# A change to a kernel

A Trainium2 kernel in raw Bass. Each change is traced through the code before it is run; then its result is given, and at the end why.

## The inputs

From the reference program:

~~~python
kernel_name = 'mk_decoder_postln_d1_seqx_r8_bb0b5a'
~~~

The reference program's inputs, by name, type and shape:

~~~text
x: float32 [16, 128, 128]
ctx_1024: float32 [16, 128, 128]
L0_attn_Wq: float32 [128, 128]
L0_attn_bq: float32 [128]
L0_attn_Wk: float32 [128, 128]
L0_attn_bk: float32 [128]
L0_attn_Wv: float32 [128, 128]
L0_attn_bv: float32 [128]
L0_attn_Wo: float32 [128, 128]
L0_attn_bo: float32 [128]
L0_attn_Weq: float32 [128, 128]
L0_attn_beq: float32 [128]
L0_attn_Wek: float32 [128, 128]
L0_attn_bek: float32 [128]
L0_attn_amp_w: float32 [16, 128]
L0_attn_amp_b: float32 [16]
L0_attn_ph_w: float32 [16, 128]
L0_attn_ph_b: float32 [16]
L0_attn_mix_w: float32 [16, 8, 8]
L0_attn_mix_b: float32 [16, 8]
L0_attn_ln_g: float32 [128]
L0_attn_ln_b: float32 [128]
L0_xattn_Wq: float32 [128, 128]
L0_xattn_bq: float32 [128]
L0_xattn_Wk: float32 [128, 128]
L0_xattn_bk: float32 [128]
L0_xattn_Wv: float32 [128, 128]
L0_xattn_bv: float32 [128]
L0_xattn_Wo: float32 [128, 128]
L0_xattn_bo: float32 [128]
L0_ffn_gate_w: float32 [16, 128]
L0_ffn_w1: float32 [16, 128, 64]
L0_ffn_w3: float32 [16, 128, 64]
L0_ffn_w2: float32 [16, 64, 128]
~~~

## The kernel

This version passes the check below. Parts that the changes do not touch are left out, as marked.

~~~python
import math
from contextlib import ExitStack
import concourse.bass as bass
from concourse import mybir
F32 = mybir.dt.float32
BF16 = mybir.dt.bfloat16
U8 = mybir.dt.uint8
ACT = mybir.ActivationFunctionType
ALU = mybir.AluOpType
AX = mybir.AxisListType
NB = 16
S = 128
D = 128
H = 16
HD = D // H
NE = 16
INTER = 64
TOPK = 4
EPS = 1e-5
SCALE = 1.0 / math.sqrt(HD)
ENT = 0.5
DECAY = 0.1
SUP = 0.3
GH = 4
NG = H // GH
Q_PART = (0, 0, 0, 1, 1, 2)
K_PART = (0, 1, 2, 0, 1, 0)
NP = len(Q_PART)
R1 = NP * 2 * HD
R2 = NP * HD
KC = NE * INTER // 128
TC = 512
NCH = NB * S // TC
WQ, WEQ, WK, WEK, WV, WO, XQ, XK, XV, XO = range(10)
VSZ = 2 * D + 2 * H
class Batch:
    def __init__(self, pair, par):
        self.pair, self.par = pair, par
        self.n = pair * 2 + par
    def back(self, lag):
        p = self.par - lag
        return Batch(self.pair + p // 2, p % 2)
    @property
    def live(self):
        return not isinstance(self.n, int) or 0 <= self.n < NB
def unit_back(b, g, lag):
    q = g - lag
    return b.back(-(q // NG)), q % NG
def build(nc, a, k, out):
    with ExitStack() as ctx:
        def sb(name, shape, dt=F32):
            return ctx.enter_context(nc.sbuf_tensor(name, shape, dt))
        def sem(name):
            return ctx.enter_context(nc.semaphore(name))
# ... lines 55 to 73 left out
        wo_t = sb("wo_t", [128, D])
# ... lines 75 to 104 left out
        stk = [sb(f"stk{p}", [128, 2, H, 2, S], BF16) for p in range(2)]
        stk2 = [stk[p][:].rearrange("p a h u t -> p a (h u t)")[:, :, 0:H * S].rearrange("p a (h t) -> p a h t", t=S)
                for p in range(2)]
        scr1 = [nc.dram_tensor(f"parts1_{p}", (2, 3, 2, 128, 2, S), BF16, kind="Internal").ap() for p in range(2)]
        scr2 = [nc.dram_tensor(f"parts2_{p}", (2, 3, 128, S), BF16, kind="Internal").ap() for p in range(2)]
        vmix = [sb(f"vmix{p}", [128, H, 2, HD]) for p in range(2)]
        mixa = sb("mixa", [128, D])
        mixb = sb("mixb", [128, D])
# ... lines 113 to 143 left out
        bank = [ctx.enter_context(nc.psum_tensor(f"bank{i}", [128, 512], F32)) for i in range(8)]
# ... lines 145 to 162 left out
        class Layer:
            def __init__(self, n, kinds, rows, spills):
# ... lines 165 to 172 left out
                self.rest = sem(f"rest{n}")
                self.mid = sem(f"mid{n}")
                self.low = sem(f"low{n}")
                self.spilled = sem(f"spilled{n}")
                self.stacked = [sem(f"stacked{n}{p}") for p in range(2)]
                self.scores = sem(f"scores{n}")
                self.picked = sem(f"picked{n}")
# ... lines 180 to 196 left out
        L1, L2 = Layer(1, slice(0, 3), R1, 3), Layer(2, slice(0, 1), R2, 1)
        rezeroed = sem("rezeroed")
        TAIL1, TAIL2 = 10, 5
# ... lines 200 to 220 left out
        FT = 10
        PE_QK, PE_BIAS, PE_W, PE_MIX, PE_SUP, PE_C, PE_VSZ = 1, 2, 5, 6, 10, 10, 14
        PE_V2 = PE_VSZ + NB
        PE_X = (3, 7, 8, 9)
        DV_STK0, DV_BIAS, DV_QK, DV_COLS, DV_MIX, DV_SUP, DV_WALL = 2, 5, 9, 13, 14, 27, 31
        DV_END = DV_WALL + NB + 6
        X_BANK, C_BANK, V_BANK = (4, 5, 7, 4), (5, 7, 4, 5), (7, 4, 5, 7)
# ... lines 228 to 230 left out
        def _(sp):
            sp.dma_start(ident[:], k["ident"]).then_inc(in_const, 16)
            def load_x(c, done):
                sp.dma_start(x_tok[:, 4 * c:4 * c + 4, :],
                             a["x"][4 * c:4 * c + 4].rearrange("b t d -> t b d")).then_inc(done, 16)
# ... lines 236 to 243 left out
            for c in range(4):
                sp.dma_start(c_tok[:, 4 * c:4 * c + 4, :],
                             a["ctx_1024"][4 * c:4 * c + 4].rearrange("b t d -> t b d")).then_inc(in_c, 16)
            sp.dma_start(sel_f[:], k["sel"].rearrange("p (c m) -> p c m", c=KC)).then_inc(in_ffn, 16)
            sp.dma_start(w1[:].rearrange("p (e i) -> p e i", e=NE),
                         a["L0_ffn_w1"].rearrange("e h i -> h e i")).then_inc(in_ffn, 16)
            sp.dma_start(w3[:].rearrange("p (e i) -> p e i", e=NE),
                         a["L0_ffn_w3"].rearrange("e h i -> h e i")).then_inc(in_ffn, 16)
            sp.dma_start(w2[:], a["L0_ffn_w2"].rearrange("(c e) i h -> (e i) c h", e=2)).then_inc(in_ffn, 16)
            def spill(L, b):
                sp.wait_ge(L.low, b.n + 1)
                plain = parts[b.par][:, :, :, 0, :].rearrange("p a c t -> p (a c) t")
                if L is L1:
                    to = scr1[b.par].rearrange("a c k p u t -> k p (a c) u t")
                    for tri in range(2):
                        sp.dma_start(to[0, :, :, tri, :], plain).then_inc(L.spilled, 16)
                    sp.dma_start(to[1], parts[b.par][:, :, :, 1:3, :].rearrange("p a c u t -> p (a c) u t")
                                 ).then_inc(L.spilled, 16)
                else:
                    sp.dma_start(scr2[b.par].rearrange("a c p t -> p (a c) t"), plain).then_inc(L.spilled, 16)
            def stack(L, b):
                sp.wait_ge(L.spilled, (b.n + 1) * L.spill_step)
                if not isinstance(b.n, int) or b.n >= 2:
                    sp.wait_ge(L.scores, NG * b.n - NG)
                if L is L1:
                    src = scr1[b.par].rearrange("a c k (f h) u t -> a c (k f) (h u t)", h=H)
                    dst = stk[b.par][:].rearrange("p a h u t -> p a (h u t)")
                else:
                    src = scr2[b.par].rearrange("a c (f h) t -> a c f (h t)", h=H)
                    dst = stk2[b.par].rearrange("p a h t -> p a (h t)")
                n = L.rows // NP
                for at, reps in ((0, 3), (3, 2), (5, 1)):
                    part = Q_PART[at]
                    sp.dma_start(dst[at * n:(at + reps) * n, 0, :],
                                 src[0, part].unsqueeze(0).broadcast_to([reps, n, src.shape[3]])
                                 ).then_inc(L.stacked[b.par], 16)
                    sp.dma_start(dst[at * n:(at + reps) * n, 1, :], src[1, 0:reps]
                                 ).then_inc(L.stacked[b.par], 16)
            def attention(L):
                def pair(p):
                    for par in range(2):
                        spill(L, Batch(p, par))
                        if L is L2 and isinstance(p, int):
                            sp.wait_ge(rezeroed, par + 1)
                        stack(L, Batch(p, par))
                pair(0)
                with sp.Fori(1, NB // 2) as p:
                    pair(p)
            sp.wait_ge(dve_set, DV_STK0)
            attention(L1)
            attention(L2)
            with sp.Fori(0, NCH) as c:
                sp.wait_ge(ftail, c * FT + FT)
                sp.dma_start(out[bass.ds(c * 4, 4)].rearrange("b t d -> t b d"), fout[:]).then_inc(stored, 16)
            sp.wait_ge(stored, 16 * NCH)
        @block.gpsimd
        def _(pool):
            def rows(dst, src):
                n = src.shape[0]
                pool.dma_start(dst, src.unsqueeze(0).broadcast_to([128, n])).then_inc(in_rows, 16)
            for r, n in enumerate(("L0_attn_bq", "L0_attn_beq", "L0_attn_bk", "L0_attn_bek", "L0_xattn_bq",
                                   "L0_xattn_bk", "L0_attn_bv")):
# ... lines 306 to 316 left out
            for p in range(2):
                pool.memset(vmix[p][:, :, 1, :], 1.0)
            def remainder(L, b):
                pool.wait_ge(L.high, b.n + 1)
                if not isinstance(b.n, int) or b.n >= 1:
                    pool.wait_ge(L.low, b.n)
                pool.tensor_tensor(rest[:, :, L.kinds, :], pf[:, :, L.kinds, :], parts[b.par][:, :, 0, L.kinds, :],
                                   ALU.subtract).then_inc(L.rest, 1)
            def lowest(L, b):
                pool.wait_ge(L.mid, b.n + 1)
                if not isinstance(b.n, int) or b.n >= 2:
                    pool.wait_ge(L.stacked[b.par], b.pair * L.stack_step)
                with nc.allow_low_precision(reason="the third of three parts"):
                    pool.tensor_tensor(parts[b.par][:, :, 2, L.kinds, :], rest[:, :, L.kinds, :],
                                       parts[b.par][:, :, 1, L.kinds, :], ALU.subtract).then_inc(L.low, 1)
            def mix_values(b):
                if isinstance(b.n, int) and b.n == 0:
                    pool.wait_ge(gate_step, 12)
                if not isinstance(b.n, int) or b.n >= 2:
                    pool.wait_ge(L1.pv, NG * b.n - NG)
                row = vsz[:, bass.ds(b.n, 1), :].rearrange("p b n -> p (b n)")
                val = row[:, 0:D]
                sup = row[:, D:2 * D].rearrange("p (h f) -> p h f", f=HD)
                c1 = coef[:, 0, bass.ds(b.n, 1), :].rearrange("p b h -> p (b h)").unsqueeze(2)
                c2 = coef[:, 1, bass.ds(b.n, 1), :].rearrange("p b h -> p (b h)").unsqueeze(2)
                ma = mixa[:].rearrange("p (h f) -> p h f", f=HD)
                mb = mixb[:].rearrange("p (h f) -> p h f", f=HD)
                pool.tensor_tensor(ma, sup, c1.broadcast_to([128, H, HD]), ALU.mult).then_inc(L1.v_step, 1)
                pool.tensor_tensor(mb[:, :, 1:HD], sup[:, :, 0:HD - 1], c2.broadcast_to([128, H, HD - 1]),
                                   ALU.mult).then_inc(L1.v_step, 1)
                pool.tensor_tensor(mb[:, :, 0:1], sup[:, :, HD - 1:HD], c2, ALU.mult).then_inc(L1.v_step, 1)
                pool.wait_ge(L1.v_step, b.n * 4 + 3)
                pool.tensor_tensor(mixc[:], mixa[:], mixb[:], ALU.add).then_inc(L1.v_step, 1)
                pool.wait_ge(L1.v_step, b.n * 4 + 4)
                pool.tensor_tensor(vmix[b.par][:, :, 0, :], mixc[:].rearrange("p (h f) -> p h f", f=HD),
                                   val.rearrange("p (h f) -> p h f", f=HD), ALU.add).then_inc(L1.v_ready, 1)
            def power(L, b, which, step, per, steps):
                pool.wait_ge(L.tail, b.n * steps + step)
                pool.tensor_tensor(rstd[:, which:which + 1], veps[:, which:which + 1], minus_half[:, 0:1],
                                   ALU.pow).then_inc(L.rstd, 1)
            def pair1(p):
                for par in range(2):
                    b = Batch(p, par)
                    ahead = b.back(-2)
                    if ahead.live:
                        remainder(L1, ahead)
                    if b.back(3).live:
                        power(L1, b.back(3), 0, 4, 2, TAIL1)
                    if ahead.live:
                        lowest(L1, ahead)
                    if b.back(3).live:
                        power(L1, b.back(3), 1, 9, 2, TAIL1)
                    if b.live:
                        mix_values(b)
            pair1(-1)
            pool.wait_ge(in_rows, 9 * 16)
            pool.wait_ge(in_x0, 16)
            pool.wait_ge(in_x, 3 * 16)
# ... lines 375 to 377 left out
                               ALU.add).then_inc(pool_set, 1)
            pair1(0)
            pair1(1)
            with pool.Fori(2, 7) as p:
                pair1(p)
            pair1(7)
            def residual_bias(lo, hi):
                pool.wait_ge(L1.tail, hi * TAIL1)
                pool.tensor_tensor(xb_all[:, lo:hi, :], x1[:, lo:hi, :],
                                   bo2[:].unsqueeze(1).broadcast_to([128, hi - lo, D]), ALU.add).then_inc(xb2, 1)
# ... lines 388 to 391 left out
            pair1(8)
            remainder(L2, Batch(0, 1))
            lowest(L2, Batch(0, 1))
            residual_bias(8, 12)
            pair1(9)
            residual_bias(12, NB)
            def values2(b):
                if isinstance(b.n, int) and b.n < 2:
                    pool.wait_ge(L1.pv, NG * NB)
                else:
                    pool.wait_ge(L2.pv, NG * b.n - NG)
                pool.tensor_copy(vmix[b.par][:, :, 0, :],
                                 v2_all[:, bass.ds(b.n, 1), :].rearrange("p b (h f) -> p (b h) f", f=HD)
                                 ).then_inc(L2.v_ready, 1)
            def pair2(p):
                for par in range(2):
                    b = Batch(p, par)
                    ahead = b.back(-2)
                    if ahead.live:
                        remainder(L2, ahead)
                        lowest(L2, ahead)
                    if b.back(1).live:
                        values2(b.back(1))
                    if b.back(3).live:
                        power(L2, b.back(3), 0, 4, 1, TAIL2)
            pair2(0)
            pair2(1)
            with pool.Fori(2, 7) as p:
                pair2(p)
            pair2(7)
            pair2(8)
            pair2(9)
            with pool.Fori(0, NCH) as c:
# ... lines 425 to 427 left out
        def _(pe):
            def project(L, b, decayed):
                if not isinstance(b.n, int) or b.n >= 1:
                    pe.wait_ge(L.proj_ev, b.n * 2)
                    if decayed:
                        pe.wait_ge(L.ent_ev, b.n * 2)
                xt = x_t[:, bass.ds(b.n * S, S)]
                if decayed:
                    for side in range(2):
                        for ent in range(2):
                            m = pe.matmul(bank[6][:, 256 * side + 128 * ent:256 * side + 128 * ent + 128],
                                          wqk1[:, side, ent, :, :].rearrange("p f h -> p (f h)"),
                                          xt, start=True, stop=True)
                else:
                    pe.matmul(bank[6][:, 0:128], xw_t[:, 0, :], xt, start=True, stop=True)
                    m = pe.matmul(bank[6][:, 128:256], xw_t[:, 1, :], c_t[:, bass.ds(b.n * S, S)],
                                  start=True, stop=True)
                m.then_inc(L.proj_done, 1)
            def score(L, b, g, decayed):
                u = b.n * NG + g
                if g == 0:
                    pe.wait_ge(L.stacked[b.par], b.pair * L.stack_step + L.stack_step)
                if not isinstance(u, int) or u >= 2:
                    pe.wait_ge(L.exped, u - 1)
                ops = stk[b.par][:, :, :, 0, :] if decayed else stk2[b.par]
                for j in range(GH):
                    m = pe.matmul(bank[g % 2][:, 128 * j:128 * j + 128], ops[:, 0, GH * g + j, :],
                                  ops[:, 1, GH * g + j, :], start=(j == 0), stop=True,
                                  skip_group_check=True)
                if decayed:
                    if not isinstance(u, int) or u >= 1:
                        pe.wait_ge(L.picked, u)
                    for j in range(GH):
                        m = pe.matmul(bank[2][:, 128 * j:128 * j + 128], stk[b.par][:, 0, GH * g + j, 1, :],
                                      stk[b.par][:, 1, GH * g + j, 1, :], start=True, stop=True)
                m.then_inc(L.scores, 1)
            def subtract_max(L, b, g):
                u = b.n * NG + g
                pe.wait_ge(L.maxed, u + 1)
                pe.matmul(bank[g % 2][:].rearrange("p (h t) -> p h t", h=GH), neg_ident[:],
                          shift[:, g % 2, :].unsqueeze(2).broadcast_to([128, GH, S]),
                          start=False, stop=True, skip_group_check=True).then_inc(L.shifted, 1)
            def turn(L, b, g):
                u = b.n * NG + g
                pe.wait_ge(L.exped, u + 1)
                if not isinstance(u, int) or u >= 1:
                    pe.wait_ge(L.turned_ev, u)
                for j in range(GH):
                    t = pe.transpose(bank[3][:, 128 * j:128 * j + 128], prob[g % 2][:, j, :], ident[:])
                t.then_inc(L.turned, 1)
# ... lines 478 to 489 left out
            def to_tokens(L, b, steps, read):
                pe.wait_ge(L.pv_ev, b.n + 1)
                if not isinstance(b.n, int) or b.n >= 1:
                    pe.wait_ge(L.tail, b.n * steps - steps + read)
                for g in range(NG):
                    t = pe.transpose(bank[7][:, 128 * g:128 * g + 128], pvs[:, g, :], ident[:])
                t.then_inc(L.o_tok, 1)
            def turn_out(L, b):
                pe.wait_ge(L.normed, b.n + 1)
                pe.transpose(bank[7][:, 0:128], attn_o[:], ident[:]).then_inc(L.o_t, 1)
            def out_product(L, b, w):
                pe.wait_ge(L.o_t_ev, b.n + 1)
                pe.matmul(bank[7][:, 128:256], attn_ot[:], w, start=True, stop=True).then_inc(L.o_out, 1)
            def pair(L, p, decayed, w, steps):
                for par in range(2):
                    bb = Batch(p, par)
                    for g in range(NG):
                        if g == 0 and bb.back(-2).live:
                            project(L, bb.back(-2), decayed)
                        b = bb.back(1)
                        if b.live:
                            score(L, b, g, decayed)
                        for lag, stage in ((1, subtract_max), (2, turn), (3, weigh)):
                            ub, ug = unit_back(b, g, lag)
                            if ub.live:
                                stage(L, ub, ug)
                        if g == 3 and bb.back(2).live:
                            to_tokens(L, bb.back(2), steps, 1)
                        if g == 0 and bb.back(3).live:
                            turn_out(L, bb.back(3))
                        if g == 1 and bb.back(3).live:
                            out_product(L, bb.back(3), w)
            def attention(L, decayed, w, steps, after_first, before_last, before_end):
                pair(L, 0, decayed, w, steps)
                after_first()
                pair(L, 1, decayed, w, steps)
                with pe.Fori(2, 7) as p:
                    pair(L, p, decayed, w, steps)
                pair(L, 7, decayed, w, steps)
                before_last()
                pair(L, 8, decayed, w, steps)
                before_end()
                pair(L, 9, decayed, w, steps)
# ... lines 533 to 540 left out
            def turn_x(c):
                for j in range(4):
                    t = pe.transpose(bank[X_BANK[c]][:, 128 * j:128 * j + 128], x_tok[:, 4 * c + j, :], ident[:])
                t.then_inc(pe_set, 1)
# ... lines 545 to 560 left out
            pe.wait_ge(in_x, 3 * 16)
            for c in range(1, 4):
                turn_x(c)
            pe.wait_ge(dve_set, DV_SUP)
            pe.matmul(bank[0][:, 0:128], wn[:, WV, :], mix_bd[:], start=True, stop=True)
            pe.matmul(bank[0][:, 128:256], bv_cols[:], mix_bd[:], start=True, stop=True).then_inc(pe_set, 1)
            pe.wait_ge(in_c, 4 * 16)
            for c in range(4):
# ... lines 569 to 590 left out
            pe.wait_ge(act_set, 8)
            def turn_chunk(x, c, to, done):
                for j in range(4):
                    t = pe.transpose(bank[to][:, 128 * j:128 * j + 128], x[:, 4 * c + j, :], ident[:])
                t.then_inc(done, 1)
            def turn_x1():
                pe.wait_ge(L1.proj_ev, 2 * NB)
                pe.wait_ge(L1.ent_ev, 2 * NB)
                for c in range(3):
                    pe.wait_ge(L1.tail, (4 * c + 4) * TAIL1)
                    if c >= 1:
                        pe.wait_ge(turn1_ev, c)
                    turn_chunk(x1, c, 6, turn1)
                pe.wait_ge(turn1_ev, 3)
                project(L2, Batch(0, 0), False)
            def turn_last_x1():
                pe.wait_ge(L1.tail, NB * TAIL1)
                pe.wait_ge(L1.picked, NG * NB)
                turn_chunk(x1, 3, 2, turn1)
            def logits(lo, hi, to):
                for b in range(lo, hi):
                    m = pe.matmul(bank[to][:, NE * (b - lo):NE * (b - lo) + NE], x_t[:, 128 * b:128 * b + 128],
                                  gate_t[:], start=True, stop=True)
                m.then_inc(route_mm, 1)
            def turn_shares(c, to):
                for j in range(4):
                    t = pe.transpose(bank[to][0:48, 64 * j:64 * j + 64].bitcast(BF16),
                                     s3[:, 4 * c + j, :, :].rearrange("p a e -> p (a e)"), ident_bf[:])
                t.then_inc(route_t, 1)
            def route_first():
                pe.wait_ge(L2.proj_ev, 2 * NB)
                pe.wait_ge(L2.tail, 8 * TAIL2)
                turn_chunk(x2, 0, 6, turn2)
                pe.wait_ge(turn1_ev, 4)
                turn_chunk(x2, 1, 2, turn2)
                pe.wait_ge(turn2_ev, 2)
                logits(0, NB // 2, 2)
            def shares_first():
                pe.wait_ge(route, RT_S3)
                turn_shares(0, 6)
                turn_shares(1, 2)
            def nothing():
                pass
            attention(L1, True, wo_t[:], TAIL1, nothing, turn_x1, lambda: project(L2, Batch(0, 1), False))
            attention(L2, False, xw_t[:, 3, :], TAIL2, turn_last_x1, route_first, shares_first)
            pe.wait_ge(L2.exped, NG * NB)
            pe.wait_ge(L2.turned_ev, NG * NB)
            pe.wait_ge(L2.pv_ev, NB)
            pe.wait_ge(route_ev, 2)
            pe.wait_ge(in_ffn, 4 * 16)
# ... lines 641 to 666 left out
            def chunk(c):
                for kk in range(KC):
                    up(c, kk)
                    if kk >= 1:
                        down_product(c, kk - 1)
                    elif not isinstance(c, int) or c >= 1:
                        down_product(c - 1, KC - 1)
# ... lines 674 to 690 left out
        def _(act):
# ... lines 692 to 697 left out
            def take_projection(L, b, decayed):
                act.wait_ge(L.proj_done, b.n + 1)
                if not isinstance(b.n, int) or b.n >= 1:
                    act.wait_ge(L.rest, b.n)
                layer = 0 if decayed else 1
                at = 256 if decayed else 128
                act.activation(pf[:, 0, 0, :], bank[6][:, 0:128], ACT.Identity, bias=bias_q[:, layer:layer + 1],
                               scale=SCALE).then_inc(L.proj_ev, 1)
                col = 2 if decayed else 5
                act.activation(pf[:, 1, 0, :], bank[6][:, at:at + 128], ACT.Identity,
                               bias=bias_t[:, col:col + 1]).then_inc(L.proj_ev, 1)
            def high(L, b, decayed):
                act.wait_ge(L.proj_ev, b.n * 2 + 2)
                if decayed:
                    act.wait_ge(L.ent_ev, b.n * 2 + 2)
                if not isinstance(b.n, int) or b.n >= 2:
                    act.wait_ge(L.spilled, b.n * L.spill_step - L.spill_step)
                act.copy(parts[b.par][:, :, 0, L.kinds, :], pf[:, :, L.kinds, :]).then_inc(L.high, 1)
            def middle(L, b):
                act.wait_ge(L.rest, b.n + 1)
                act.copy(parts[b.par][:, :, 1, L.kinds, :], rest[:, :, L.kinds, :]).then_inc(L.mid, 1)
            def exponent(L, b, g):
                u = b.n * NG + g
                act.wait_ge(L.shifted, u + 1)
                if not isinstance(u, int) or u >= 2:
                    act.wait_ge(L.turned, u - 1)
                act.activation(prob[g % 2][:].rearrange("p h t -> p (h t)"), bank[g % 2][:], ACT.Exp
                               ).then_inc(L.exped, 1)
            def take_turned(L, b, g):
                u = b.n * NG + g
                act.wait_ge(L.turned, u + 1)
                if not isinstance(u, int) or u >= 2:
                    act.wait_ge(L.pv, u - 1)
                act.copy(prob_t[g % 2][:].rearrange("p h t -> p (h t)"), bank[3][:]).then_inc(L.turned_ev, 1)
            def take_pv(L, b):
                act.wait_ge(L.pv, b.n * NG + NG)
                if not isinstance(b.n, int) or b.n >= 1:
                    act.wait_ge(L.o_tok, b.n)
                act.copy(pvs[:].rearrange("p g t -> p (g t)"), bank[4 + b.par][:]).then_inc(L.pv_ev, 1)
            def take_out(L, b):
                act.wait_ge(L.o_t, b.n + 1)
                if not isinstance(b.n, int) or b.n >= 1:
                    act.wait_ge(L.o_out, b.n)
                act.copy(attn_ot[:], bank[7][:, 0:128]).then_inc(L.o_t_ev, 1)
            def pair(L, p, decayed):
                for par in range(2):
                    bb = Batch(p, par)
                    for g in range(NG):
                        ahead = bb.back(-2)
                        if g == 0 and ahead.live:
                            take_projection(L, ahead, decayed)
                            if not decayed:
                                high(L, ahead, decayed)
                        if g == 2 and ahead.live and not decayed:
                            middle(L, ahead)
                        b = bb.back(1)
                        for lag, stage in ((1, exponent), (2, take_turned)):
                            ub, ug = unit_back(b, g, lag)
                            if ub.live:
                                stage(L, ub, ug)
                        if g == 1 and ahead.live and decayed:
                            high(L, ahead, decayed)
                        if g == 2 and bb.back(2).live:
                            take_pv(L, bb.back(2))
                        if g == 3 and ahead.live and decayed:
                            middle(L, ahead)
                        if L is L2 and isinstance(p, int) and (p, par, g) == (8, 0, 0):
                            route_exponent(0, NB // 2, 2)
                        if g == 0 and bb.back(3).live:
                            take_out(L, bb.back(3))
            def attention(L, decayed, after_first, before_last, before_end):
                pair(L, 0, decayed)
                after_first()
                pair(L, 1, decayed)
                with act.Fori(2, 7) as p:
                    pair(L, p, decayed)
                pair(L, 7, decayed)
                before_last()
                pair(L, 8, decayed)
                before_end()
                pair(L, 9, decayed)
            def take_x(c):
                act.wait_ge(pe_set, PE_X[c])
                act.copy(x_t[:, 512 * c:512 * c + 512], bank[X_BANK[c]][:]).then_inc(act_set, 1)
# ... lines 782 to 786 left out
                take_x(1 + par)
                middle(L1, Batch(0, par))
            take_x(3)
            for c in range(4):
                act.wait_ge(pe_set, PE_C + c + 1)
                act.copy(c_t[:, 512 * c:512 * c + 512], bank[C_BANK[c]][:]).then_inc(act_set, 1)
            act.wait_ge(dve_set, DV_WALL + NB)
# ... lines 794 to 801 left out
            def take_chunk(c, frm, made, done):
                act.wait_ge(made, c + 1)
                act.copy(x_t[:, 512 * c:512 * c + 512], bank[frm][:]).then_inc(done, 1)
            def first_parts2(par):
                take_projection(L2, Batch(0, par), False)
                high(L2, Batch(0, par), False)
                middle(L2, Batch(0, par))
            def take_x1():
                for c in range(3):
                    take_chunk(c, 6, turn1, turn1_ev)
                act.wait_ge(L1.rest, NB)
                act.wait_ge(L1.spilled, NB * L1.spill_step)
                first_parts2(0)
            def take_shares(c, frm):
                act.wait_ge(route_t, c + 1)
                act.copy(st[0:48, 512 * c:512 * c + 512], bank[frm][0:48, 0:256].bitcast(BF16)
                         ).then_inc(route_ev, 1)
            def take_x2():
                take_chunk(0, 6, turn2, turn2_ev)
                take_chunk(1, 2, turn2, turn2_ev)
            def route_exponent(lo, hi, steps):
                act.wait_ge(route, steps)
                act.activation(rt[:, 1, lo:hi, :], rt[:, 0, lo:hi, :], ACT.Exp).then_inc(route_exp, 1)
            def route_between():
                take_shares(0, 6)
                take_shares(1, 2)
            def nothing():
                pass
            attention(L1, True, nothing, take_x1, lambda: first_parts2(1))
            attention(L2, False, lambda: take_chunk(3, 2, turn1, turn1_ev), take_x2, route_between)
            def gate(c, kk):
                u = c * KC + kk
                act.wait_ge(gate_mm, u + 1)
                if not isinstance(u, int) or u >= 2:
                    act.wait_ge(glu, u - 1)
                act.activation(sg[kk % 2], bank[kk % 2][:], ACT.Silu).then_inc(silu, 1)
# ... lines 838 to 851 left out
        def _(dve):
            made = [0]
            def step(ins):
                made[0] += 1
                ins.then_inc(dve_set, 1)
                return made[0]
            def after(n):
                dve.wait_ge(dve_set, n)
            def carry():
                dve.memset(waiter[:, 0:1], 0.0)
            def entangled(b):
                dve.wait_ge(L1.proj_ev, b.n * 2 + 2)
                if not isinstance(b.n, int) or b.n >= 1:
                    dve.wait_ge(L1.rest, b.n)
                dve.memset(waiter[:, 1:2], 0.0)
                for side in range(2):
                    dve.scalar_tensor_tensor(
                        pf[:, side, 1:3, :],
                        bank[6][:, 256 * side + 128:256 * side + 256].unsqueeze(1).broadcast_to([128, 2, S]),
                        bias_t[:, 2 * side + 1:2 * side + 2], feat[:, side, :, :], ALU.add, ALU.mult
                        ).then_inc(L1.ent_ev, 1)
# ... lines 873 to 917 left out
            n = step(dve.tensor_copy(mix_bd[:], bank[3][:, 0:128]))
            assert n == DV_SUP
            entangled(Batch(0, 1))
            dve.wait_ge(in_rows, 9 * 16)
            step(dve.tensor_copy(row_bias[:, 0:D], row_in[:, 0:D]))
            step(dve.tensor_copy(row_bias[:, 2 * D:VSZ], row_in[:, 2 * D:VSZ]))
            dve.wait_ge(pe_set, PE_SUP)
# ... lines 925 to 951 left out
            def pick(L, b, g):
                u = b.n * NG + g
                dve.wait_ge(L.scores, u + 1)
                carry()
                dve.copy_predicated(bank[g % 2][:].rearrange("p (h t) -> p h t", h=GH),
                                    upper[:].unsqueeze(1).broadcast_to([128, GH, S]),
                                    bank[2][:].rearrange("p (h t) -> p h t", h=GH)).then_inc(L.picked, 1)
            def maximum(L, b, g, decayed):
                u = b.n * NG + g
                if decayed:
                    dve.wait_ge(L.picked, u + 1)
                else:
                    dve.wait_ge(L.scores, u + 1)
                if not isinstance(u, int) or u >= 2:
                    dve.wait_ge(L.shifted, u - 1)
                with nc.allow_low_precision(reason="the shift cancels"):
                    dve.tensor_reduce(shift[:, g % 2, :], bank[g % 2][:].rearrange("p (h t) -> p h t", h=GH),
                                      AX.X, ALU.max).then_inc(L.maxed, 1)
            def divide(L, b):
                dve.wait_ge(L.o_tok, b.n + 1)
                o = bank[7][:].rearrange("p (h r) -> p h r", r=32)
                dve.reciprocal(rden[:], o[:, :, HD:HD + 1].rearrange("p h r -> p (h r)")).then_inc(L.norm_step, 1)
                dve.wait_ge(L.norm_step, b.n + 1)
                if not isinstance(b.n, int) or b.n >= 1:
                    dve.wait_ge(L.o_t, b.n)
                dve.tensor_tensor(attn_o[:].rearrange("p (h f) -> p h f", f=HD), o[:, :, 0:HD],
                                  rden[:].unsqueeze(2).broadcast_to([128, H, HD]), ALU.mult).then_inc(L.normed, 1)
# ... lines 979 to 995 left out
            def norm_out(L, b, which, src, dst, steps, need):
                dve.wait_ge(L.rstd, need)
                dve.tensor_scalar(dst[:, bass.ds(b.n, 1), :].rearrange("p b n -> p (b n)"), src,
                                  mv[:, which, 0:1], rstd[:, which:which + 1],
                                  ALU.subtract, ALU.mult).then_inc(L.tail, 1)
# ... lines 1001 to 1011 left out
            def pair1(p):
                for par in range(2):
                    bb = Batch(p, par)
                    for g in range(NG):
                        b = bb.back(1)
                        if b.live:
                            pick(L1, b, g)
                            maximum(L1, b, g, True)
                        if g == 0 and bb.back(-2).live:
                            entangled(bb.back(-2))
                        if g == 3 and bb.back(2).live:
                            divide(L1, bb.back(2))
                        if g == 2 and bb.back(3).live:
                            residual(L1, bb.back(3), TAIL1)
                        if g == 3 and bb.back(3).live:
                            inner(bb.back(3))
                        if g == 1 and bb.back(4).live:
                            c = bb.back(4)
                            norm_out(L1, c, 1, res2[:], x1, TAIL1, c.n * 2 + 2)
            def pair2(p):
                for par in range(2):
                    bb = Batch(p, par)
                    for g in range(NG):
                        b = bb.back(1)
                        if b.live:
                            maximum(L2, b, g, False)
                        if g == 3 and bb.back(2).live:
                            divide(L2, bb.back(2))
                        if g == 2 and bb.back(3).live:
                            residual(L2, bb.back(3), TAIL2)
                        if g == 3 and bb.back(3).live:
                            c = bb.back(3)
                            norm_out(L2, c, 0, res[:], x2, TAIL2, c.n + 1)
                        if isinstance(p, int) and p == 8:
                            route_stage(NG * par + g, 0, NB // 2, 2)
            dve.wait_ge(pool_set, 2)
            pair1(0)
            pair1(1)
            with dve.Fori(2, 7) as p:
                pair1(p)
            pair1(7)
            dve.wait_ge(L1.scores, NG * NB - NG)
            dve.memset(stk2[0], 0.0).then_inc(rezeroed, 1)
            pair1(8)
# ... lines 1056 to 1061 left out
            def rstep(ins):
                done[0] += 1
                ins.then_inc(route, 1)
                dve.wait_ge(route, done[0])
            def route_stage(n, lo, hi, at):
                def by_expert(t):
                    return t.unsqueeze(2).broadcast_to([128, hi - lo, NE])
# ... lines 1069 to 1101 left out
                else:
# ... lines 1103 to 1106 left out
                    rstep(dve.tensor_copy(s3[:, lo:hi, 2, :], r[1]))
            def scan(r, src, sh, dst):
                rstep(dve.tensor_copy(r[dst][:, :, 0:sh], r[src][:, :, 0:sh]))
                rstep(dve.tensor_tensor(r[dst][:, :, sh:NE], r[src][:, :, sh:NE], r[src][:, :, 0:NE - sh], ALU.add))
            pair2(0)
            dve.wait_ge(xb2, 3)
            pair2(1)
            with dve.Fori(2, 7) as p:
                pair2(p)
            pair2(7)
            pair2(8)
            pair2(9)
            assert done[0] == RT_S3, done[0]
# ... lines 1120 to 1150 left out
            def chunk(c):
                for kk in range(KC):
                    glu_step(c, kk)
                    if kk in (1, 3) and (not isinstance(c, int) or c >= 1):
                        finish(c - 1, kk // 2)
                    if isinstance(c, int) and c == 1:
                        route_stage(kk, NB // 2, NB, 7)
# ... lines 1158 to 1163 left out
_OUTS = [((NB, S, D), "float32")]
def kernel(**inputs):
# ... lines 1166 to 1172 left out
        for tri, way in ((0, 1.0), (1, -1.0)):
# ... lines 1174 to 1190 left out
    for name in inputs:
        v = _np.ascontiguousarray(inputs[name])
        arrays[f"in_{name}_dram"] = v
        args[name] = nc.dram_tensor(f"in_{name}_dram", v.shape, _mybir.dt.from_np(v.dtype), kind="ExternalInput").ap()
    for name, v in consts.items():
        v = _np.ascontiguousarray(v.astype(_np.float32))
        arrays[f"const_{name}_dram"] = v
        kargs[name] = nc.dram_tensor(f"const_{name}_dram", v.shape, _mybir.dt.from_np(v.dtype), kind="ExternalInput").ap()
    outs = []
    for i, (shape, dtype) in enumerate(_OUTS):
        outs.append(nc.dram_tensor(f"out_{i}_dram", shape, _mybir.dt.from_np(_np.dtype(dtype)), kind="ExternalOutput").ap())
# ... lines 1202 to 1205 left out
~~~

## The check

Each version is built for the chip and then run in the instruction-level simulator with its race detector on. The run must end, and the outputs must be finite and agree with the reference within bounds. A version can fail by a data race, a semaphore race, a deadlock, NaN or inf, wrong values, a read of memory that it has not written, or a refusal by the build. The simulator fills memory that was never written with NaN and refuses most reads of bytes that still belong to an earlier tile.

## Change 1, to the kernel above

~~~diff
--- before.py
+++ after.py
@@ -105,8 +105,8 @@
         stk = [sb(f"stk{p}", [128, 2, H, 2, S], BF16) for p in range(2)]
         stk2 = [stk[p][:].rearrange("p a h u t -> p a (h u t)")[:, :, 0:H * S].rearrange("p a (h t) -> p a h t", t=S)
                 for p in range(2)]
-        scr1 = [nc.dram_tensor(f"parts1_{p}", (2, 3, 2, 128, 2, S), BF16, kind="Internal").ap() for p in range(2)]
-        scr2 = [nc.dram_tensor(f"parts2_{p}", (2, 3, 128, S), BF16, kind="Internal").ap() for p in range(2)]
+        scr1 = nc.dram_tensor("parts1_dram", (NB, 2, 3, 2, 128, 2, S), BF16, kind="Internal").ap()
+        scr2 = nc.dram_tensor("parts2_dram", (NB, 2, 3, 128, S), BF16, kind="Internal").ap()
         vmix = [sb(f"vmix{p}", [128, H, 2, HD]) for p in range(2)]
         mixa = sb("mixa", [128, D])
         mixb = sb("mixb", [128, D])
@@ -173,7 +173,7 @@
                 self.rest = sem(f"rest{n}")
                 self.mid = sem(f"mid{n}")
                 self.low = sem(f"low{n}")
-                self.spilled = sem(f"spilled{n}")
+                self.spilled = [sem(f"spilled{n}{p}") for p in range(2)]
                 self.stacked = [sem(f"stacked{n}{p}") for p in range(2)]
                 self.scores = sem(f"scores{n}")
                 self.picked = sem(f"picked{n}")
@@ -254,22 +254,22 @@
                 sp.wait_ge(L.low, b.n + 1)
                 plain = parts[b.par][:, :, :, 0, :].rearrange("p a c t -> p (a c) t")
                 if L is L1:
-                    to = scr1[b.par].rearrange("a c k p u t -> k p (a c) u t")
+                    to = scr1[bass.ds(b.n, 1)].rearrange("b a c k p u t -> k p (b a c) u t")
                     for tri in range(2):
-                        sp.dma_start(to[0, :, :, tri, :], plain).then_inc(L.spilled, 16)
+                        sp.dma_start(to[0, :, :, tri, :], plain).then_inc(L.spilled[b.par], 16)
                     sp.dma_start(to[1], parts[b.par][:, :, :, 1:3, :].rearrange("p a c u t -> p (a c) u t")
-                                 ).then_inc(L.spilled, 16)
+                                 ).then_inc(L.spilled[b.par], 16)
                 else:
-                    sp.dma_start(scr2[b.par].rearrange("a c p t -> p (a c) t"), plain).then_inc(L.spilled, 16)
+                    sp.dma_start(scr2[bass.ds(b.n, 1)].rearrange("b a c p t -> p (b a c) t"), plain).then_inc(L.spilled[b.par], 16)
             def stack(L, b):
-                sp.wait_ge(L.spilled, (b.n + 1) * L.spill_step)
+                sp.wait_ge(L.spilled[b.par], b.pair * L.spill_step + L.spill_step)
                 if not isinstance(b.n, int) or b.n >= 2:
                     sp.wait_ge(L.scores, NG * b.n - NG)
                 if L is L1:
-                    src = scr1[b.par].rearrange("a c k (f h) u t -> a c (k f) (h u t)", h=H)
+                    src = scr1[bass.ds(b.n, 1)].rearrange("b a c k (f h) u t -> a (b c) (k f) (h u t)", h=H)
                     dst = stk[b.par][:].rearrange("p a h u t -> p a (h u t)")
                 else:
-                    src = scr2[b.par].rearrange("a c (f h) t -> a c f (h t)", h=H)
+                    src = scr2[bass.ds(b.n, 1)].rearrange("b a c (f h) t -> a (b c) f (h t)", h=H)
                     dst = stk2[b.par].rearrange("p a h t -> p a (h t)")
                 n = L.rows // NP
                 for at, reps in ((0, 3), (3, 2), (5, 1)):
@@ -282,13 +282,17 @@
             def attention(L):
                 def pair(p):
                     for par in range(2):
-                        spill(L, Batch(p, par))
-                        if L is L2 and isinstance(p, int):
+                        b = Batch(p, par)
+                        if b.back(-1).live:
+                            spill(L, b.back(-1))
+                        if L is L2 and isinstance(p, int) and p == 0:
                             sp.wait_ge(rezeroed, par + 1)
-                        stack(L, Batch(p, par))
+                        stack(L, b)
+                spill(L, Batch(0, 0))
                 pair(0)
-                with sp.Fori(1, NB // 2) as p:
+                with sp.Fori(1, NB // 2 - 1) as p:
                     pair(p)
+                pair(NB // 2 - 1)
             sp.wait_ge(dve_set, DV_STK0)
             attention(L1)
             attention(L2)
@@ -324,8 +328,6 @@
                                    ALU.subtract).then_inc(L.rest, 1)
             def lowest(L, b):
                 pool.wait_ge(L.mid, b.n + 1)
-                if not isinstance(b.n, int) or b.n >= 2:
-                    pool.wait_ge(L.stacked[b.par], b.pair * L.stack_step)
                 with nc.allow_low_precision(reason="the third of three parts"):
                     pool.tensor_tensor(parts[b.par][:, :, 2, L.kinds, :], rest[:, :, L.kinds, :],
                                        parts[b.par][:, :, 1, L.kinds, :], ALU.subtract).then_inc(L.low, 1)
@@ -357,18 +359,19 @@
             def pair1(p):
                 for par in range(2):
                     b = Batch(p, par)
-                    ahead = b.back(-2)
-                    if ahead.live:
-                        remainder(L1, ahead)
+                    if b.back(-2).live:
+                        lowest(L1, b.back(-2))
                     if b.back(3).live:
                         power(L1, b.back(3), 0, 4, 2, TAIL1)
-                    if ahead.live:
-                        lowest(L1, ahead)
-                    if b.back(3).live:
                         power(L1, b.back(3), 1, 9, 2, TAIL1)
+                    if b.back(-3).live:
+                        remainder(L1, b.back(-3))
                     if b.live:
                         mix_values(b)
-            pair1(-1)
+            for par in range(2):
+                remainder(L1, Batch(0, par))
+                lowest(L1, Batch(0, par))
+            remainder(L1, Batch(1, 0))
             pool.wait_ge(in_rows, 9 * 16)
             pool.wait_ge(in_x0, 16)
             pool.wait_ge(in_x, 3 * 16)
@@ -378,8 +381,9 @@
                                ALU.add).then_inc(pool_set, 1)
             pair1(0)
             pair1(1)
-            with pool.Fori(2, 7) as p:
+            with pool.Fori(2, 6) as p:
                 pair1(p)
+            pair1(6)
             pair1(7)
             def residual_bias(lo, hi):
                 pool.wait_ge(L1.tail, hi * TAIL1)
@@ -392,6 +396,7 @@
             pair1(8)
             remainder(L2, Batch(0, 1))
             lowest(L2, Batch(0, 1))
+            remainder(L2, Batch(1, 0))
             residual_bias(8, 12)
             pair1(9)
             residual_bias(12, NB)
@@ -406,18 +411,19 @@
             def pair2(p):
                 for par in range(2):
                     b = Batch(p, par)
-                    ahead = b.back(-2)
-                    if ahead.live:
-                        remainder(L2, ahead)
-                        lowest(L2, ahead)
+                    if b.back(-2).live:
+                        lowest(L2, b.back(-2))
                     if b.back(1).live:
                         values2(b.back(1))
                     if b.back(3).live:
                         power(L2, b.back(3), 0, 4, 1, TAIL2)
+                    if b.back(-3).live:
+                        remainder(L2, b.back(-3))
             pair2(0)
             pair2(1)
-            with pool.Fori(2, 7) as p:
+            with pool.Fori(2, 6) as p:
                 pair2(p)
+            pair2(6)
             pair2(7)
             pair2(8)
             pair2(9)
@@ -504,8 +510,8 @@
                 for par in range(2):
                     bb = Batch(p, par)
                     for g in range(NG):
-                        if g == 0 and bb.back(-2).live:
-                            project(L, bb.back(-2), decayed)
+                        if g == 2 and bb.back(-3).live:
+                            project(L, bb.back(-3), decayed)
                         b = bb.back(1)
                         if b.live:
                             score(L, b, g, decayed)
@@ -523,8 +529,9 @@
                 pair(L, 0, decayed, w, steps)
                 after_first()
                 pair(L, 1, decayed, w, steps)
-                with pe.Fori(2, 7) as p:
+                with pe.Fori(2, 6) as p:
                     pair(L, p, decayed, w, steps)
+                pair(L, 6, decayed, w, steps)
                 pair(L, 7, decayed, w, steps)
                 before_last()
                 pair(L, 8, decayed, w, steps)
@@ -561,6 +568,7 @@
             pe.wait_ge(in_x, 3 * 16)
             for c in range(1, 4):
                 turn_x(c)
+            project(L1, Batch(1, 0), True)
             pe.wait_ge(dve_set, DV_SUP)
             pe.matmul(bank[0][:, 0:128], wn[:, WV, :], mix_bd[:], start=True, stop=True)
             pe.matmul(bank[0][:, 128:256], bv_cols[:], mix_bd[:], start=True, stop=True).then_inc(pe_set, 1)
@@ -593,7 +601,7 @@
                 for j in range(4):
                     t = pe.transpose(bank[to][:, 128 * j:128 * j + 128], x[:, 4 * c + j, :], ident[:])
                 t.then_inc(done, 1)
-            def turn_x1():
+            def project_first():
                 pe.wait_ge(L1.proj_ev, 2 * NB)
                 pe.wait_ge(L1.ent_ev, 2 * NB)
                 for c in range(3):
@@ -603,6 +611,9 @@
                     turn_chunk(x1, c, 6, turn1)
                 pe.wait_ge(turn1_ev, 3)
                 project(L2, Batch(0, 0), False)
+            def project_second():
+                project(L2, Batch(0, 1), False)
+                project(L2, Batch(1, 0), False)
             def turn_last_x1():
                 pe.wait_ge(L1.tail, NB * TAIL1)
                 pe.wait_ge(L1.picked, NG * NB)
@@ -631,7 +642,7 @@
                 turn_shares(1, 2)
             def nothing():
                 pass
-            attention(L1, True, wo_t[:], TAIL1, nothing, turn_x1, lambda: project(L2, Batch(0, 1), False))
+            attention(L1, True, wo_t[:], TAIL1, nothing, project_first, project_second)
             attention(L2, False, xw_t[:, 3, :], TAIL2, turn_last_x1, route_first, shares_first)
             pe.wait_ge(L2.exped, NG * NB)
             pe.wait_ge(L2.turned_ev, NG * NB)
@@ -711,7 +722,7 @@
                 if decayed:
                     act.wait_ge(L.ent_ev, b.n * 2 + 2)
                 if not isinstance(b.n, int) or b.n >= 2:
-                    act.wait_ge(L.spilled, b.n * L.spill_step - L.spill_step)
+                    act.wait_ge(L.spilled[b.par], b.pair * L.spill_step)
                 act.copy(parts[b.par][:, :, 0, L.kinds, :], pf[:, :, L.kinds, :]).then_inc(L.high, 1)
             def middle(L, b):
                 act.wait_ge(L.rest, b.n + 1)
@@ -743,24 +754,19 @@
                 for par in range(2):
                     bb = Batch(p, par)
                     for g in range(NG):
-                        ahead = bb.back(-2)
-                        if g == 0 and ahead.live:
-                            take_projection(L, ahead, decayed)
-                            if not decayed:
-                                high(L, ahead, decayed)
-                        if g == 2 and ahead.live and not decayed:
-                            middle(L, ahead)
+                        if g == 2 and bb.back(-3).live:
+                            take_projection(L, bb.back(-3), decayed)
                         b = bb.back(1)
                         for lag, stage in ((1, exponent), (2, take_turned)):
                             ub, ug = unit_back(b, g, lag)
                             if ub.live:
                                 stage(L, ub, ug)
-                        if g == 1 and ahead.live and decayed:
-                            high(L, ahead, decayed)
+                        if g == 3 and bb.back(-3).live:
+                            high(L, bb.back(-3), decayed)
                         if g == 2 and bb.back(2).live:
                             take_pv(L, bb.back(2))
-                        if g == 3 and ahead.live and decayed:
-                            middle(L, ahead)
+                        if g == 0 and bb.back(-2).live:
+                            middle(L, bb.back(-2))
                         if L is L2 and isinstance(p, int) and (p, par, g) == (8, 0, 0):
                             route_exponent(0, NB // 2, 2)
                         if g == 0 and bb.back(3).live:
@@ -769,8 +775,9 @@
                 pair(L, 0, decayed)
                 after_first()
                 pair(L, 1, decayed)
-                with act.Fori(2, 7) as p:
+                with act.Fori(2, 6) as p:
                     pair(L, p, decayed)
+                pair(L, 6, decayed)
                 pair(L, 7, decayed)
                 before_last()
                 pair(L, 8, decayed)
@@ -787,6 +794,8 @@
                 take_x(1 + par)
                 middle(L1, Batch(0, par))
             take_x(3)
+            take_projection(L1, Batch(1, 0), True)
+            high(L1, Batch(1, 0), True)
             for c in range(4):
                 act.wait_ge(pe_set, PE_C + c + 1)
                 act.copy(c_t[:, 512 * c:512 * c + 512], bank[C_BANK[c]][:]).then_inc(act_set, 1)
@@ -810,8 +819,13 @@
                 for c in range(3):
                     take_chunk(c, 6, turn1, turn1_ev)
                 act.wait_ge(L1.rest, NB)
-                act.wait_ge(L1.spilled, NB * L1.spill_step)
+                for p in range(2):
+                    act.wait_ge(L1.spilled[p], NB // 2 * L1.spill_step)
                 first_parts2(0)
+            def take_second():
+                first_parts2(1)
+                take_projection(L2, Batch(1, 0), False)
+                high(L2, Batch(1, 0), False)
             def take_shares(c, frm):
                 act.wait_ge(route_t, c + 1)
                 act.copy(st[0:48, 512 * c:512 * c + 512], bank[frm][0:48, 0:256].bitcast(BF16)
@@ -827,7 +841,7 @@
                 take_shares(1, 2)
             def nothing():
                 pass
-            attention(L1, True, nothing, take_x1, lambda: first_parts2(1))
+            attention(L1, True, nothing, take_x1, take_second)
             attention(L2, False, lambda: take_chunk(3, 2, turn1, turn1_ev), take_x2, route_between)
             def gate(c, kk):
                 u = c * KC + kk
@@ -918,6 +932,7 @@
             n = step(dve.tensor_copy(mix_bd[:], bank[3][:, 0:128]))
             assert n == DV_SUP
             entangled(Batch(0, 1))
+            entangled(Batch(1, 0))
             dve.wait_ge(in_rows, 9 * 16)
             step(dve.tensor_copy(row_bias[:, 0:D], row_in[:, 0:D]))
             step(dve.tensor_copy(row_bias[:, 2 * D:VSZ], row_in[:, 2 * D:VSZ]))
@@ -1017,8 +1032,8 @@
                         if b.live:
                             pick(L1, b, g)
                             maximum(L1, b, g, True)
-                        if g == 0 and bb.back(-2).live:
-                            entangled(bb.back(-2))
+                        if g == 2 and bb.back(-3).live:
+                            entangled(bb.back(-3))
                         if g == 3 and bb.back(2).live:
                             divide(L1, bb.back(2))
                         if g == 2 and bb.back(3).live:
@@ -1047,8 +1062,9 @@
             dve.wait_ge(pool_set, 2)
             pair1(0)
             pair1(1)
-            with dve.Fori(2, 7) as p:
+            with dve.Fori(2, 6) as p:
                 pair1(p)
+            pair1(6)
             pair1(7)
             dve.wait_ge(L1.scores, NG * NB - NG)
             dve.memset(stk2[0], 0.0).then_inc(rezeroed, 1)
@@ -1111,8 +1127,9 @@
             pair2(0)
             dve.wait_ge(xb2, 3)
             pair2(1)
-            with dve.Fori(2, 7) as p:
+            with dve.Fori(2, 6) as p:
                 pair2(p)
+            pair2(6)
             pair2(7)
             pair2(8)
             pair2(9)
~~~

### Trace

**Step 1. The diff by hunk.**
- `scr1`, `scr2`: one DRAM slot per batch instead of two in rotation.
- `spilled`: a semaphore per parity.
- SP: `spill`/`stack` address `bass.ds(b.n, 1)`; `spill` runs one batch ahead; loop 1..6, trip 7 unrolled.
- Pool `lowest`: wait on `L.stacked` removed.
- Pool `pair1`/`pair2`: `lowest(b+2)`, powers, then `remainder(b+3)`; new prologue; `remainder(L2, 2)` after `lowest(L2, 1)`.
- PE: `project(b+3)` at g=2 (bank 6), plus setup `project(L1, 2)` and `project_second`.
- Act: `take_projection(b+3)` g=2, `high(b+3)` g=3, `middle(b+2)` g=0; setup and `take_second`; `spilled` waits.
- DVE: `entangled(b+3)` g=2, setup `entangled(2)`; all loops 2..5, pair 6 unrolled.

**Step 2. Scratch slots and shapes.** For L1 a slot is (2,3,2,128,2,S). `"b a c k p u t -> k p (b a c) u t"` gives 6 parts on the merged dim, matching `plain` (128, 6, S). `"... -> a (b c) (k f) (h u t)"` leaves shape (2,3,2·8,H·2·S), so `src[0, part]`, `src[1, 0:reps]` and `src.shape[3]` keep their meaning. The b dim has size 1, so it adds no step to either merge. Each slot is written once per layer array, before `stack` reads it.

**Step 3. Is the removed `stacked` wait needed?** It kept `spill(b)` from overwriting scratch that `stack(b-2)` read. With NB slots those bytes differ. It also stood before the write of `parts[par][...,2]`. `lowest(b)` waits `mid >= b+1`; `middle(b)` waits `rest >= b+1`; `remainder(b)` waits `high >= b+1`; `high(b)` waits `spilled[par] >= pair*spill_step`. For b=2 that is one full spill of batch 0, for b=14 seven spills. So every read of `parts[par]` by the older spill DMAs has completed. This closes through `high`.

**Step 4. Can `spilled` waits be met by other increments?** Spill(b+2) is issued in SP iteration b+1, after `stack(b)`, which waited `b.pair*step + step`. Thus no two spills of one parity are in flight, as the Trainium skill's DMA page asks when it warns that DMAs sharing a semaphore can fill each other's count. `high(b+2)` waits on exactly the completed total, and spill(b+2) depends on that `high`. `spill_step` is set in lines not shown, with 3 and 1 passed as `spills`; its use per batch is unchanged.

**Step 5. SP trips.** `spill(0)`; p=0: spill 1, stack 0, spill 2, stack 1. p=3: spill 7, stack 6, spill 8, stack 7. p=6: spill 14 precedes stack 13. `pair(7)`: spill 15, stack 14, then 16 is not live, stack 15. The symbolic `back(-1)` for par 1 gives pair+1, par 0, correct. `stack(b)` still waits `scores >= 4b-4`, so batch b-2 has left `stk[par]`.

**Step 6. `rest` and `pf` with depth three.** `remainder(b+3)` waits `low >= b+3`, so `lowest(b+2)` has read `rest`, and `middle(b+2)` before it. `take_projection(b+3)` and `entangled(b+3)` wait `rest >= b+3`, so `remainder(b+2)` has read `pf`, and `high(b+2)` finished before that. Bank 6: `project(b+3)` waits `proj_ev` and `ent_ev >= 2(b+3)`; DVE reads only after `proj_ev >= 2(b+3)+2`, when Act's reads are over. No two engines meet in the bank.

**Step 7. Loop bounds.** Iteration b handles b+3: 0 gives 3, 11 gives 14 (last of `Fori(2, 6)`), 12 gives 15 in the unrolled pair 6, and 13 gives 16, not live. `lowest` and `middle` at b+2 end at 15 in iteration 13, also in pair 6. Symbolic par 1: `back(-3)` is pair+2, par 0, n=2p+4, correct.

**Step 8. Setup, is there a cycle?** PE `project(L1, 2)` waits `proj_ev >= 4`, `ent_ev >= 4`, after `turn_x(3)`. DVE reaches `entangled(1)` after DV_SUP, whose copy reads bank 3; PE_MIX=6 precedes PE_X[1]=7, so nothing after the new project is required. Act takes x chunk 3 (pe_set 9), then batch 2: `rest >= 2` comes from pool's `remainder(1)`. `entangled(2)` then has `proj_ev` 6. `high(2)` waits `ent_ev` 6 and `spilled[0]` of spill 0, which needs only `low >= 1` and DV_STK0=2. Pool's `remainder(2)` follows and the pool moves on to `pool_set`. Batch 2 of `x_t` lies in columns 256–383, chunk 0, as batches 0 and 1. Act lines 782-786 and PE lines 545-560 are partly left out.

**Step 9. Steady cycle, L1 iteration b.** Act g=0 does exponent and `take_turned`, then `middle(b+2)`, needing pool's `remainder(b+2)` at the end of iteration b-1's powers. That follows `power(b-4, 1)`, which needs DVE `inner(b-4)` at g=3 of b-1. DVE there needs `scores` (b-2,3), `shifted` (b-2,1) and `o_tok` (b-3). PE g=3 of b-1 needs `exped` (b-2,1) and `pv_ev` (b-3), both from Act g=2 of b-1. All lie earlier than Act g=0 of b. `high(b+3)` at g=3 needs `ent_ev` from DVE g=2 and spill(b+1), whose `low` is pool iteration b-1 and whose SP predecessor `stack(b-1)` waits scores of b-3. `mix_values(b)` comes after `remainder(b+3)`, but `weigh` of b first falls at PE iteration b+1, g=3. No cycle.

**Step 10. Iteration 0.** Pool waits for `high(3)` before `mix_values(0)`. Act reaches it once DVE setup is finished; DVE waits `pool_set` 2, raised before pool `pair1(0)`. The printed lines show no return edge.

**Step 11. Handover to L2.** `take_x1` waits `spilled[p] >= 8*step` on both parities, covering batches 14 and 15 before `parts` is reused; that also implies `low` 16, so `rest` is free. `project(L2, 2)` waits `proj_ev >= 4`, reads chunk 0 of `x_t` after `turn1_ev >= 3`. `high(L2, 2)` waits `spilled[0] >= 16`: SP finishes L1 (`stack(15)` needs scores 56), then `spill(L2, 0)` needs L2 `low` 1. It is not behind `rezeroed`, since `spill(0)` and `spill(1)` are both issued before that wait. Pool's `remainder(L2, 2)` is before `pair1(9)`; Act supplies `high(3rd)` before its own pair 9.

**Step 12. L2 steady and end.** Pool iteration b: `lowest(b+2)`, `values2(b-1)` (pv through b-3), power from DVE g=2, `remainder(b+3)`. Act's next g=0 consumes it; `take_out(b-3)` needed by that power lies in Act g=0 of b, behind a remainder from b-1. Batch 12 projects at iteration 9, behind chunk 3's copy after Act's pair 0. `route_first` waits `proj_ev >= 32`, reached at iteration 12, before it touches bank 6.

**Step 13. Weighing.** No fault was found. The riskiest access is `high(b+3)` writing `parts` of the parity whose spill is most recent; `act.wait_ge(L.spilled[b.par], b.pair * L.spill_step)` closes it. The remaining doubt is the size-1 merge in `(b c)` under a register offset, and the hidden setup lines. The forecast is a pass.

Verdict before the run: it passes the check (chance of passing: 85 in 100).

### Result

The version passed the check.

## Why change 1 passed

A near version failed with a semaphore race:

~~~text
SemaphoreRace: Activation (I-3597) waits for semaphore $125 spilled1 >= 48, which can be met by SP (I-77) (incremented it to 16), SP (I-78) (incremented it to 32), SP (I-79) (incremented it to 48) and also by SP (I-79) (incremented it to 48), SP (I-81) (incremented it to 64), SP (I-82) (incremented it to 80): on hardware the wait may pass after either.
~~~

From that version to this one:

~~~diff
--- before.py
+++ after.py
@@ -174,5 +174,5 @@
                 self.mid = sem(f"mid{n}")
                 self.low = sem(f"low{n}")
-                self.spilled = sem(f"spilled{n}")
+                self.spilled = [sem(f"spilled{n}{p}") for p in range(2)]
                 self.stacked = [sem(f"stacked{n}{p}") for p in range(2)]
                 self.scores = sem(f"scores{n}")
@@ -257,11 +257,11 @@
                     to = scr1[bass.ds(b.n, 1)].rearrange("b a c k p u t -> k p (b a c) u t")
                     for tri in range(2):
-                        sp.dma_start(to[0, :, :, tri, :], plain).then_inc(L.spilled, 16)
+                        sp.dma_start(to[0, :, :, tri, :], plain).then_inc(L.spilled[b.par], 16)
                     sp.dma_start(to[1], parts[b.par][:, :, :, 1:3, :].rearrange("p a c u t -> p (a c) u t")
-                                 ).then_inc(L.spilled, 16)
+                                 ).then_inc(L.spilled[b.par], 16)
                 else:
-                    sp.dma_start(scr2[bass.ds(b.n, 1)].rearrange("b a c p t -> p (b a c) t"), plain).then_inc(L.spilled, 16)
+                    sp.dma_start(scr2[bass.ds(b.n, 1)].rearrange("b a c p t -> p (b a c) t"), plain).then_inc(L.spilled[b.par], 16)
             def stack(L, b):
-                sp.wait_ge(L.spilled, (b.n + 1) * L.spill_step)
+                sp.wait_ge(L.spilled[b.par], b.pair * L.spill_step + L.spill_step)
                 if not isinstance(b.n, int) or b.n >= 2:
                     sp.wait_ge(L.scores, NG * b.n - NG)
@@ -723,5 +723,5 @@
                     act.wait_ge(L.ent_ev, b.n * 2 + 2)
                 if not isinstance(b.n, int) or b.n >= 2:
-                    act.wait_ge(L.spilled, b.n * L.spill_step - L.spill_step)
+                    act.wait_ge(L.spilled[b.par], b.pair * L.spill_step)
                 act.copy(parts[b.par][:, :, 0, L.kinds, :], pf[:, :, L.kinds, :]).then_inc(L.high, 1)
             def middle(L, b):
@@ -820,5 +820,6 @@
                     take_chunk(c, 6, turn1, turn1_ev)
                 act.wait_ge(L1.rest, NB)
-                act.wait_ge(L1.spilled, NB * L1.spill_step)
+                for p in range(2):
+                    act.wait_ge(L1.spilled[p], NB // 2 * L1.spill_step)
                 first_parts2(0)
             def take_second():
~~~

The change lets SP issue `spill(L, b.back(-1))` before `stack(L, b)`, so spills of two neighbouring batches can be in flight together. The weakest place is therefore a wait that reads spill completion as a count.

In the near version both batches increment one `L.spilled`. The message shows I-77, I-78 and I-79 bringing `spilled1` to 48, while I-79, I-81 and I-82 together can also satisfy the Activation wait for 48. That wait is likely `high` for batch 2: `b.n * L.spill_step - L.spill_step` gives 48 if the step is 48. The DMA page of the Trainium skill gives the reason. Engines finish independently, so a later DMA's early increments can fill an earlier one's count. `parts[0]` could then be overwritten while batch 0 is still being spilled.

This version gives each parity its own semaphore. Batch 1 increments `L.spilled[1]` and batch 2 increments `L.spilled[0]`. Batch 2 is spilled only after `stack` of batch 0 has passed `sp.wait_ge(L.spilled[b.par], b.pair * L.spill_step + L.spill_step)`. `high` waits for `b.pair * L.spill_step`, the complete total of the earlier spills of its parity. Batch 2's spill also needs `low`, which itself follows that `high`.

The kernel before the change could keep one semaphore because its `stack` waited for each spill before the next was issued.

The trace in hindsight. The forecast was right. Step 4 decided it: it found that spills of one parity never overlap across batches. Step 3 supplied the other half, that `high` guards `parts` once the `stacked` wait is gone. Steps 4 and 8 rested on left-out lines: the assignment of `spill_step`, and parts of the setup. Step 9 relied on the hidden `inner`, and Step 12 on the hidden `residual`. In Step 13 two doubts stayed open, the size-1 merge in `(b c)` under a register offset and the setup order. The pass settles both for the build and the simulator; a chip run is not run.

To carry over. When a change issues the next batch's DMA before the wait on the current one, check whether the two increment one semaphore. For each wait on a semaphore, check also that every increment it does not count is ordered after the wait or after the increments it counts.
